# A change to a kernel

A Trainium2 kernel in raw Bass. Each change is traced through the code before it is run; then its result is given, and at the end why.

## The inputs

The reference program's inputs, by name, type and shape:

~~~text
L0_attn_x: float32 [2, 1024, 128]
L0_attn_w_qkv: float32 [384, 128]
L0_attn_w_out: float32 [128, 128]
L0_ffn_gate_W: float32 [128, 8]
L0_ffn_gate_b: float32 [8]
L0_ffn_W1: float32 [8, 128, 256]
L0_ffn_b1: float32 [8, 256]
L0_ffn_W2: float32 [8, 256, 128]
L0_ffn_b2: float32 [8, 128]
L0_ffn_ln_gamma: float32 [128]
L0_ffn_ln_beta: float32 [128]
~~~

## The kernel

This version passes the check below. Parts that the changes do not touch are left out, as marked.

~~~python
import concourse.bass as bass
from concourse import mybir
from contextlib import ExitStack
def preln_block_kernel(nc, x, wqkvT, woT, gateW, gateb, W1, W2, bias, gamma, beta,
                       ident, identb, kconst, qconst, maxsel, prefmask, prefmaskT,
                       headsel, selgrp, upper, onesb, upto, steps, out):
    fp32 = mybir.dt.float32
    bf16 = mybir.dt.bfloat16
    i32 = mybir.dt.int32
    ALU = mybir.AluOpType
    ACT = mybir.ActivationFunctionType
    AX = mybir.AxisListType
    D = 128
    NH, HD = 16, 8
    SEQ = 1024
    W, PRE = 64, 16
    ST = 512
    NS = 4
    NT = ST // 128
    NC = ST // W
    NB = NS // 2
    BT = SEQ // 128
    E, HID = 8, 256
    NBLK = BT + E - 1
    CH = 5
    NCH = NBLK // CH
    NPROD = 6
    ROWS = NPROD * HD
    MROW = ROWS + 1
    NU = NT * 5
    EPS = 1e-5
    SCALE = float(HD) ** -0.5
    XM = 64
    QPUT = [(0, 0, 3, 1), (1, 3, 5, 1), (2, 5, 6, 1)]
    KPUT = [(0, 1, 6, 2), (1, 2, 5, 2), (2, 0, 1, 1)]
    qd = nc.dram_tensor("qstack", [NS, NPROD, HD, NH, ST], bf16).ap()
    kd = nc.dram_tensor("kstack", [NB, NPROD, HD, NH, SEQ], bf16).ap()
    xs = [nc.dram_tensor(f"slots_in{b}", [NBLK * 128, D], fp32).ap() for b in range(NB)]
    ys = [nc.dram_tensor(f"slots_out{i}", [NBLK * 128, D], fp32).ap() for i in range(2 * NB)]
    ctx = ExitStack()
    with ctx:
        def sb(name, shape, dt=fp32):
            return ctx.enter_context(nc.sbuf_tensor(name, shape, dt))
        def sem(name):
            return ctx.enter_context(nc.semaphore(name))
# ... lines 46 to 55 left out
        gam_s = sb("gam_s", [128, D])
        bet_s = sb("bet_s", [128, D])
        id_s = sb("id_s", [128, 128])
        idb_s = sb("idb_s", [128, 128], bf16)
        up_s = sb("up_s", [128, 128], bf16)
        ones_s = sb("ones_s", [128, 128], bf16)
# ... lines 62 to 71 left out
        x_s = sb("x_s", [128, NS, NT, D])
        st6 = sb("st6", [128, NT, 6])
        mv = sb("mv", [128, NT, 2])
        veps = sb("veps", [128, NT])
        rstd = sb("rstd", [128, NT])
# ... lines 77 to 80 left out
        bst = scr[:, :, :].rearrange("p a t -> p (a t)").rearrange("p (t d) -> p t d", d=D)
# ... lines 82 to 87 left out
        yg = parts[:, :, :, :].rearrange("p a j t -> p (a j t)").bitcast(fp32)\
# ... lines 89 to 93 left out
        QS = sb("QS", [128, 2, NH, ST], bf16)
        KS = sb("KS", [128, 2, NH, NC, 2 * W], bf16)
# ... lines 96 to 101 left out
        PG = pgx[:, 0:2 * ST].rearrange("p (g t) -> p g t", g=2)
        xin = pgx[:, :].rearrange("p (a j d) -> p a j d", a=2, j=CH)
        PT = sb("PT", [128, 2, NH, W])
# ... lines 105 to 111 left out
        oT = sb("oT", [128, 2, D])
        xn2 = sb("xn2", [128, NS, NT, D])
        xn2T = kf
        lg = sb("lg", [128, BT, E])
        lg2 = sb("lg2", [128, BT, E])
        tmp8 = sb("tmp8", [128, BT, E])
        pk = sb("pk", [128, BT, 2])
        top = sb("top", [128, 2, BT])
        oh = sb("oh", [128, BT, 2, E])
        ohb = sb("ohb", [128, BT, 2, E], bf16)
        dif = sb("dif", [128, BT, E + 1])
# ... lines 123 to 126 left out
        cnt = sb("cnt", [128, 2 * E])
# ... lines 128 to 142 left out
        yb = ptf[:, 0:2 * CH * D].rearrange("p (a j d) -> p a j d", a=2, j=CH)
        pb = [ctx.enter_context(nc.psum_tensor(f"bank{i}", [128, 512], fp32)) for i in range(2)]
        ring = ctx.enter_context(nc.psum_tensor("ring", [128, 4, 512], fp32))
        pa = [ctx.enter_context(nc.psum_tensor(f"aux{i}", [128, 512], fp32)) for i in range(2)]
# ... lines 147 to 151 left out
            yga_in ygb_in bst_ok yg_used z_ok stats3 rstd3_ok outs_ok out_wr dchain pchain""".split()
        s = {n: sem(n) for n in names}
        block = ctx.enter_context(nc.Block())
        ORDER = ["A0", "A1", "C0", "D0", "E0", "A2", "D1", "E1", "G0", "A3", "D2", "E2", "R0", "D3", "M0",
                 "E3", "G1", "R1", "R2", "M1", "N0", "R3", "N1"]
        GATHERS = ["M0", "M1", "N0", "N1"]
        def run(**stages):
            for st in ORDER:
                if st[0] in stages:
                    stages[st[0]](int(st[1]))
        def psum_read(eng, st):
            k, n = st[0], int(st[1])
            if k == "A":
                eng.wait_ge(s["v_ok"], 2 * (n + 1))
                eng.wait_ge(s["vg_ok"], 2 * (n // 2 + 1))
            if k == "C" or (k == "D" and n + 1 < NS):
                eng.wait_ge(s["mhl"], 2 * (n + 1) + (2 if k == "D" else 0))
            if k == "D":
                eng.wait_ge(s["pt_ok"], NC * (n + 1))
                eng.wait_ge(s["oS_ok"], 4 * (n + 1))
            if k == "E":
                eng.wait_ge(s["x1_ok"], NT * (n + 1))
                eng.wait_ge(s["lg_ok"], n + 1)
            if k == "G":
                eng.wait_ge(s["pos_ok"], n + 1)
            if k == "R":
                for q in ("xT_ok", "hs_ok", "hT_ok", "yb_ok"):
                    eng.wait_ge(s[q], NBLK * (n + 1))
        def stage_before(st):
            i = ORDER.index(st) - 1
            while ORDER[i][0] in "MN":
                i -= 1
            return ORDER[i]
        def rows_stored(eng, i):
            end = NCH * (i + 1)
            eng.wait_ge(s["ys_wr0"], 16 * ((end + 1) // 2))
            eng.wait_ge(s["ys_wr1"], 16 * (end // 2))
        def units_at(c):
            return range(NU * c // NC, NU * (c + 1) // NC)
# ... lines 191 to 193 left out
        def _(sp):
# ... lines 195 to 237 left out
            def maxima(n):
                sp.wait_ge(s["mhl"], 2 * (n + 1))
                sp.dma_start(QS[MROW:MROW + 1, n % 2, :, :], mh[:, :]).then_inc(s["m_in"], 16)
                sp.dma_start(QS[MROW + 1:MROW + 2, n % 2, :, :], ml[:, :]).then_inc(s["m_in"], 16)
            def D_(n):
                if n + 1 < NS:
                    maxima(n + 1)
            def load(K):
                i, k = K // NCH, K % NCH
                sp.wait_ge(s[f"xs_wr{i}"], 16 * BT)
                if K % NCH < 2 and i != 2:
                    sp.wait_ge(s["pv_ok"], NC * min(NS, i + 3))
                if K >= 2:
                    sp.wait_ge(s["xT_ps"], CH * (K - 1))
                sp.dma_start(xin[:, K % 2], xs[i // 2].rearrange("(k j p) d -> k p j d", j=CH, p=128)[k])\
                    .then_inc(s[f"xin_in{K % 2}"], 16)
            def R_(i):
                if i != 2:
                    load(NCH * i)
                    load(NCH * i + 1)
                load(NCH * i + 2)
                for k in range(NCH):
                    K = NCH * i + k
                    sp.wait_ge(s["yb_ok"], CH * (K + 1))
                    sp.dma_start(ys[i].rearrange("(k j p) d -> k p j d", j=CH, p=128)[k], yb[:, K % 2])\
                        .then_inc(s[f"ys_wr{K % 2}"], 16)
                    if i == 1 and k < 2:
                        load(NCH * 2 + k)
            def N_(b):
                for n in (2 * b, 2 * b + 1):
                    sp.wait_ge(s["outs_ok"], n + 1)
                    sp.dma_start(ov[n], xn2[:, n]).then_inc(s["out_wr"], 16)
# ... lines 270 to 272 left out
        def _(pool):
            count = [0]
            def link(ins):
                count[0] += 1
                ins.then_inc(s["pchain"], 1)
                pool.wait_ge(s["pchain"], count[0])
# ... lines 279 to 282 left out
            def inv_std(var_ok, n, done):
                pool.wait_ge(s[var_ok], n + 1)
                link(nc.gpsimd.tensor_scalar(veps[:, :], mv[:, :, 1], EPS, None, ALU.add))
                nc.gpsimd.tensor_tensor(rstd[:, :], veps[:, :], half_s[:, :], ALU.pow).then_inc(s[done], 1)
            def A_(n):
                inv_std("stats", n, "rstd_ok")
                if n == 0:
                    nc.gpsimd.memset(vg[:], 0.0).then_inc(s["vones"], 1)
                    nc.gpsimd.memset(vaug[:], 1.0).then_inc(s["vones"], 1)
                pool.wait_ge(s["qf_ok"], n + 1)
                if n >= 1:
                    pool.wait_ge(s["qd_wr"], 96 * n)
                q = qf[:, n % 2, :]
                link(nc.gpsimd.tensor_copy(qp[:, 0, :], q))
                link(nc.gpsimd.tensor_tensor(qr, q, qp[:, 0, :], ALU.subtract))
                link(nc.gpsimd.tensor_copy(qp[:, 1, :], qr))
                nc.gpsimd.tensor_tensor(qp[:, 2, :], qr, qp[:, 1, :], ALU.subtract)\
                    .then_inc(s["qparts"], 1)
            def E_(n):
                inv_std("stats2", n, "rstd2_ok")
            def scatter(b, r, t, rows):
                nc.gpsimd.indirect_dma_start(
                    out=xs[b], out_offset=bass.IndirectOffsetOnAxis(ap=pos[:, b, t, r:r + 1], axis=0),
                    in_=rows, in_offset=None).then_inc(s[f"xs_wr{2 * b + r}"], 16)
            def G_(b):
                pool.wait_ge(s["pos_ok"], b + 1)
                pool.wait_ge(s["zs_wr"], 16 * NB)
                for t in range(BT):
                    scatter(b, 0, t, xn2[:, 2 * b + t // NT, t % NT, :])
            def gathers(st, b, r):
                q = GATHERS.index(st)
                rows_stored(pool, 2 * b + r)
                if q == 0:
                    pool.wait_ge(s["kd_wr"], 96 * NS)
                    pool.wait_ge(s["qd_wr"], 96 * NS)
                for t in range(BT):
                    if q >= 1 and t % NT == 0:
                        pool.wait_ge(s["yg_used"], 2 * (q - 1) + t // NT + 1)
                    nc.gpsimd.indirect_dma_start(
                        out=yg[:, t, :], out_offset=None, in_=ys[2 * b + r],
                        in_offset=bass.IndirectOffsetOnAxis(ap=pos[:, b, t, r:r + 1], axis=0))\
                        .then_inc(s["yga_in" if t < NT else "ygb_in"], 16)
            def M_(b):
                gathers(f"M{b}", b, 0)
                for t in range(BT):
                    if t % NT == 0:
                        pool.wait_ge(s["bst_ok"], 2 * b + t // NT + 1)
                    scatter(b, 1, t, bst[:, t, :])
            def N_(b):
                gathers(f"N{b}", b, 1)
                for n in (2 * b, 2 * b + 1):
                    inv_std("stats3", n, "rstd3_ok")
            run(A=A_, E=E_, G=G_, M=M_, N=N_)
        @block.scalar
        def _(act):
            cs = [(kc_s[:, :, :], kconst), (qc_s[:, :], qconst), (idb_s[:, :], identb),
# ... lines 339 to 350 left out
            def late_loads():
                for dst, src in fs:
                    act.dma_start(dst, src).then_inc(s["f_in"], 16)
            def A_(n):
# ... lines 355 to 366 left out
                act.wait_ge(s["k_ps"], n + 1)
                if n >= 1:
                    act.wait_ge(s["kparts"], n)
                if n >= 2:
                    act.wait_ge(s["lg_ps"], n - 1)
                nc.scalar.copy(kf[:, :], pa[1][:, :]).then_inc(s["kf_ok"], 1)
                act.wait_ge(s["q_ps"], n + 1)
                if n >= 2:
# ... lines 375 to 386 left out
            def D_(n):
                for g in range(2):
                    act.wait_ge(s["pg_ps"], 2 * n + g + 1)
                    if n >= 1 and g == 0:
                        act.wait_ge(s["pv_ok"], NC * n)
                    if n == 3 and g == 0:
                        act.wait_ge(s["xT_ps"], NBLK)
                    nc.scalar.activation(PG[:, g, :], pa[g][:, :], ACT.Exp).then_inc(s["pg_ok"], 1)
                if n == 3:
                    rows_stored(act, 0)
                for c in range(NC):
                    i = NC * n + c
                    act.wait_ge(s["s2_ps"], i + 1)
                    if i >= 2:
                        act.wait_ge(s["pv_ok"], i - 1)
                    nc.scalar.activation(PT[:, i % 2].rearrange("p (g h) q -> p g (h q)", g=2),
                                         ring[:, 2 * (i % 2):2 * (i % 2) + 2, :], ACT.Exp)\
                        .then_inc(s["pt_ok"], 1)
                    if c % 4 == 0 and c > 0:
                        output(n, c // 4 - 1)
                output(n, 1)
            def output(n, hf):
                act.wait_ge(s["pv_ok"], NC * n + 4 * (hf + 1))
                if n >= 1 and hf == 0:
                    act.wait_ge(s["oT_ps"], NT * n)
                if n == 3 and hf == 0:
                    act.wait_ge(s["y_ps"], NBLK)
                nc.scalar.copy(oS[:, hf, 0:2], pb[0][:, :].rearrange("p (g q) -> p g q", g=2))\
                    .then_inc(s["oS_ok"], 1)
            def E_(n):
                for t in range(NT):
                    i = NT * n + t
                    act.wait_ge(s["o2_ps"], i + 1)
                    if i >= 2:
                        act.wait_ge(s["att_ps"], i - 1)
                    nc.scalar.copy(oT[:, i % 2, :], ring[:, t, 0:D]).then_inc(s["oT_ok"], 1)
                act.wait_ge(s["xn2T_ps"], n + 1)
                if n >= 1:
                    act.wait_ge(s["lg_ps"], n)
                nc.scalar.copy(xn2T[:, :], pa[0][:, :]).then_inc(s["xn2T_ok"], 1)
            def G_(b):
                act.wait_ge(s["dif_ok"], b + 1)
                nc.scalar.activation(ex[:, :, :], dif[:, :, :], ACT.Exp).then_inc(s["ex_ok"], 1)
            def R_(n):
                for st in range(NBLK + 3):
                    j, jy = st - 1, st - 3
                    if 0 <= j < NBLK:
                        i = NBLK * n + j
                        act.wait_ge(s["hm_ps"], i + 1)
                        if i >= 2:
                            act.wait_ge(s["hT_ps"], i - 1)
                        nc.scalar.activation(hs[:, i % 2, :], ring[:, i % 2, 0:HID], ACT.Relu)\
                            .then_inc(s["hs_ok"], 1)
                    if 0 <= jy < NBLK:
                        i = NBLK * n + jy
                        K = NCH * n + jy // CH
                        act.wait_ge(s["y_ps"], i + 1)
                        if K >= 2 and jy % CH == 0:
                            act.wait_ge(s[f"ys_wr{K % 2}"], 16 * (K // 2))
                        nc.scalar.copy(yb[:, K % 2, jy % CH, :], pb[i % 2][:, 0:D]).then_inc(s["yb_ok"], 1)
            run(A=A_, D=D_, E=E_, G=G_, R=R_)
        @block.tensor
        def _(pe):
            mm = nc.tensor.matmul
            def A_(n):
                slot = n % 2
                if n == 0:
                    pe.wait_ge(s["i_in"], 16)
                else:
                    psum_read(pe, stage_before(f"A{n}"))
                pe.wait_ge(s["xn_ok"], NT * (n + 1))
                for t in range(NT):
                    last = nc.tensor.transpose(pa[0][:, t * 128:(t + 1) * 128], xn[:, t, :], id_s[:, :])
                last.then_inc(s["xnT_ps"], 1)
                pe.wait_ge(s["xnT_ok"], n + 1 + n // 2 + 1)
                if n == 0:
                    pe.wait_ge(s["w_in"], 5 * 16)
                xt = xnT[:, slot, XM:XM + ST]
                mm(pa[1][:, :], wqkv_s[:, D:2 * D], xt, start=True, stop=True).then_inc(s["k_ps"], 1)
                mm(pa[0][:, :], wqkv_s[:, 0:D], xt, start=True, stop=True).then_inc(s["q_ps"], 1)
                for k in range(2):
                    pe.wait_ge(s["kf_ok" if k == 0 else "qf_ok"], n + 1)
                    for t in range(NT):
                        c = t * 128 + (XM if k == 0 else 0)
                        last = mm(pa[1 - k][:, t * 128:(t + 1) * 128], xnT[:, slot, c:c + 128],
                                  wqkv_s[:, 2 * D:3 * D], start=True, stop=True)
                    last.then_inc(s["v_ps"], 1)
                if slot == 0:
                    pe.wait_ge(s["xg_ok"], n // 2 + 1)
                    pe.wait_ge(s["v_ok"], 2 * n + 1)
                    mm(pa[1][:, 0:D], xg[:, :, :].rearrange("p a k -> p (a k)"), wqkv_s[:, 2 * D:3 * D],
                       start=True, stop=True).then_inc(s["vg_ps"], 1)
# ... lines 479 to 505 left out
            def turn_maxima(n):
                pe.wait_ge(s["mt_ok"], n + 1)
                for t in range(NT):
                    last = nc.tensor.transpose(pa[0][0:NH, t * 128:(t + 1) * 128], mt[:, t, :], id_s[:, :])
                last.then_inc(s["mT_ps"], 1)
# ... lines 511 to 516 left out
            def D_(n):
# ... lines 518 to 565 left out
                        for u in units_at(c):
                            unit(n + 1, u)
                    values(c)
                if n + 1 < NS:
                    turn_maxima(n + 1)
            def E_(n):
                psum_read(pe, f"D{n}")
                for t in range(NT):
                    i = NT * n + t
                    if t >= 2:
                        pe.wait_ge(s["otok_ok"], i - 1)
# ... lines 577 to 604 left out
                mm(ring[:, i % 4, D:2 * D], oT[:, i % 2, :], wo_s[:, :], start=True, stop=True)\
                    .then_inc(s["att_ps"], 1)
            def G_(b):
                psum_read(pe, stage_before(f"G{b}"))
                pe.wait_ge(s["oh_ok"], b + 1)
                def row(t):
                    return ohb[:, t].rearrange("p r e -> p (r e)")
                C = 2 * E
                mm(pb[0][:, 0:BT * C], up_s[:, :], ohb[:, :, :, :].rearrange("p t r e -> p (t r e)"),
                   start=True, stop=True, skip_group_check=True)
                for t in range(BT - 1):
                    mm(pb[0][:, (t + 1) * C:BT * C].rearrange("p (t c) -> p t c", c=C), ones_s[:, :],
                       row(t)[:, None, :].broadcast_to((128, BT - 1 - t, C)),
                       start=False, stop=True, skip_group_check=True)
                for t in range(BT):
                    last = mm(pb[1][:, 0:C], ones_s[:, :], row(t), start=(t == 0), stop=(t == BT - 1))
                last.then_inc(s["pos_ps"], 1)
            def R_(n):
                psum_read(pe, stage_before(f"R{n}"))
                b, r = n // 2, n % 2
                pe.wait_ge(s["eb_ok"], b + 1)
                if n == 0:
                    pe.wait_ge(s["bp_in"], 48)
# ... lines 628 to 630 left out
                for st in range(NBLK + 3):
                    if st < NBLK:
                        i = NBLK * n + st
                        K = NCH * n + st // CH
# ... lines 635 to 670 left out
        def _(dve):
            v = nc.vector
            count = [0]
            def link(ins):
                count[0] += 1
                ins.then_inc(s["dchain"], 1)
                dve.wait_ge(s["dchain"], count[0])
            def stats(src, n, var_ok):
                for t in range(NT):
                    last = v.bn_stats(st6[:, t, :], src(t))
                link(last)
                for t in range(NT):
                    last = v.bn_aggr(mv[:, t, :], st6[:, t, :])
                last.then_inc(s[var_ok], 1)
            def A_(n):
                if n >= 1:
                    dve.wait_ge(s["xnT_ps"], n)
                    dve.wait_ge(s["qparts"], n)
                if n == 2:
                    dve.wait_ge(s["xn2_ok"], NT * (n - 1))
                if n == 3:
                    dve.wait_ge(s["xn2_ok"], NT * (n - 1))
                if n == 1:
                    dve.wait_ge(s["xn_ok"], NT)
                dve.wait_ge(s[f"x_in{n}"], 16)
                stats(lambda t: x_s[:, n, t, :], n, "stats")
                dve.wait_ge(s["rstd_ok"], n + 1)
                dve.wait_ge(s["stats"], n + 1)
                for t in range(NT):
                    v.tensor_scalar(xn[:, t, :], x_s[:, n, t, :], mv[:, t, 0:1], rstd[:, t:t + 1],
                                    ALU.subtract, ALU.mult).then_inc(s["xn_ok"], 1)
                if n == 0:
                    dve.wait_ge(s["c_in"], 96)
                    for slot in range(2):
                        v.tensor_copy(KS[:, slot].rearrange("p h c k -> p h (c k)"),
# ... lines 706 to 726 left out
                v.tensor_tensor(kp[:, 2, :], kr, kp[:, 1, :], ALU.subtract).then_inc(s["kparts"], 1)
# ... lines 728 to 752 left out
            def maxima(n):
                dve.wait_ge(s["max_ok"], NU * (n + 1))
                v.tensor_tensor(mt[:, :, :], m4[:, :, :], mg[:, :, :], ALU.max).then_inc(s["mt_ok"], 1)
                dve.wait_ge(s["mT_ps"], n + 1)
                if n >= 1:
                    dve.wait_ge(s["m_in"], 32 * n)
                    dve.wait_ge(s["pg_ps"], 2 * n)
                v.tensor_copy(mh[:, :], pa[0][0:NH, :]).then_inc(s["mhl"], 1)
                dve.wait_ge(s["mhl"], 2 * n + 1)
                v.tensor_tensor(ml[:, :], pa[0][0:NH, :], mh[:, :], ALU.subtract).then_inc(s["mhl"], 1)
# ... lines 763 to 766 left out
            def D_(n):
                if n >= 1:
                    dve.wait_ge(s["mt_ok"], n)
                for c in range(NC):
                    if n + 1 < NS:
                        for u in units_at(c):
                            unit_max(n + 1, u)
                    if c % 4 == 3:
                        hf = c // 4
                        dve.wait_ge(s["pv_ok"], NC * n + 4 * (hf + 1))
                        if n >= 1:
                            dve.wait_ge(s["oT_ps"], NT * n)
                        v.tensor_copy(oS[:, hf, 2:4], pb[1][:, :].rearrange("p (g q) -> p g q", g=2))\
                            .then_inc(s["oS_ok"], 1)
                if n + 1 < NS:
                    maxima(n + 1)
            def E_(n):
                for t in range(NT):
# ... lines 785 to 802 left out
                for t in range(NT):
                    v.tensor_scalar(xn2[:, n, t, :], x_s[:, n, t, :], mv[:, t, 0:1], rstd[:, t:t + 1],
                                    ALU.subtract, ALU.mult).then_inc(s["xn2_ok"], 1)
                if n == 0:
                    dve.wait_ge(s["f_in"], 12 * 16)
                dve.wait_ge(s["lg_ps"], n + 1)
                v.tensor_tensor(lg[:, (n % 2) * NT:(n % 2 + 1) * NT, :],
                                pa[1][:, 0:NT * E].rearrange("p (t e) -> p t e", t=NT),
                                gb_s[:, None, :].broadcast_to((128, NT, E)), ALU.add).then_inc(s["lg_ok"], 1)
            def G_(b):
                dve.wait_ge(s["lg_ok"], 2 * (b + 1))
                io = steps_s[:, None, 0:E].broadcast_to((128, BT, E))
                def bc(a):
                    return a[:, :, None].broadcast_to((128, BT, E))
                cur = lg
                for r in range(2):
                    link(v.tensor_reduce(top[:, r, :], cur[:, :, :], AX.X, ALU.max))
                    link(v.tensor_tensor(tmp8[:, :, :], cur[:, :, :], bc(top[:, r, :]), ALU.is_lt))
                    link(v.scalar_tensor_tensor(tmp8[:, :, :], tmp8[:, :, :], 16.0, io, ALU.mult, ALU.add))
                    link(v.tensor_reduce(pk[:, :, r], tmp8[:, :, :], AX.X, ALU.min))
                    link(v.tensor_tensor(oh[:, :, r, :], bc(pk[:, :, r]), io, ALU.is_equal))
                    if r == 0:
                        link(v.scalar_tensor_tensor(lg2[:, :, :], oh[:, :, 0, :], -3.0e38, lg[:, :, :],
                                                    ALU.mult, ALU.add))
                        cur = lg2
                v.tensor_copy(ohb[:, :, :, :], oh[:, :, :, :]).then_inc(s["oh_ok"], 1)
                v.tensor_tensor(dif[:, :, 0:E], lg[:, :, :], bc(top[:, 0, :]), ALU.subtract)
                v.tensor_tensor(dif[:, :, E], top[:, 1, :], top[:, 0, :], ALU.subtract).then_inc(s["dif_ok"], 1)
                dve.wait_ge(s["pos_ps"], b + 1)
                link(v.tensor_copy(cnt[:, :], pb[1][:, 0:2 * E]))
                link(v.scalar_tensor_tensor(cmp_, steps_s[:, None, 0:BT].broadcast_to((128, 2 * E, BT)), 128.0,
                                            cnt[:, :, None].broadcast_to((128, 2 * E, BT)), ALU.mult, ALU.is_lt))
                link(v.tensor_reduce(nblk[:, :, :].rearrange("p r e -> p (r e)"), cmp_, AX.X, ALU.add))
# ... lines 836 to 840 left out
                link(v.tensor_tensor(begb[:, :], endb[:, :, :].rearrange("p r e -> p (r e)"),
                                     nblk[:, :, :].rearrange("p r e -> p (r e)"), ALU.subtract))
                link(v.scalar_tensor_tensor(slot_of, begb[:, None, :].broadcast_to((128, BT, 2 * E)), 128.0,
                                            pb[0][:, 0:BT * 2 * E].rearrange("p (t c) -> p t c", t=BT),
                                            ALU.mult, ALU.add))
                link(v.tensor_tensor(slot_of, slot_of, oh[:, :, :, :].rearrange("p t r e -> p t (r e)"), ALU.mult))
                link(v.tensor_reduce(posf[:, :, :], slot_of.rearrange("p t (r e) -> p t r e", r=2), AX.X, ALU.add))
# ... lines 848 to 857 left out
                link(v.reciprocal(rdn[:, :], dn[:, :]))
                v.tensor_copy(val[:, b, :, 0], rdn[:, :])
                link(v.tensor_tensor(val[:, b, :, 1], ex[:, :, E], rdn[:, :], ALU.mult))
            def R_(n):
                for st in range(NBLK + 2):
                    if st < NBLK:
                        i = NBLK * n + st
                        dve.wait_ge(s["xT_ps"], i + 1)
                        if i >= 2:
                            dve.wait_ge(s["hm_ps"], i - 1)
                        v.tensor_copy(xT[:, i % 2, :], pa[i % 2][:, 0:128]).then_inc(s["xT_ok"], 1)
                    if st >= 2:
                        i = NBLK * n + st - 2
                        dve.wait_ge(s["hT_ps"], i + 1)
                        if i >= 2:
                            dve.wait_ge(s["y_ps"], i - 1)
                        v.tensor_copy(hT[:, i % 2, :], ring[:, 2 + i % 2, 0:HID]).then_inc(s["hT_ok"], 1)
            def rows_in(q, hf):
                dve.wait_ge(s["yga_in" if hf == 0 else "ygb_in"], 16 * NT * (q + 1))
            def weigh(b, r, hf):
                for t in range(NT):
                    k = hf * NT + t
                    last = v.scalar_tensor_tensor(xn2[:, 2 * b + hf, t, :], yg[:, k, :], val[:, b, k, r:r + 1],
                                                  xn2[:, 2 * b + hf, t, :], ALU.mult, ALU.add)
                return last
            def M_(b):
                for hf in range(2):
                    rows_in(GATHERS.index(f"M{b}"), hf)
                    v.scalar_tensor_tensor(bst[:, hf * NT:(hf + 1) * NT, :], yg[:, hf * NT:(hf + 1) * NT, :], 0.5,
                                           xn2[:, 2 * b + hf], ALU.mult, ALU.add).then_inc(s["bst_ok"], 1)
                for hf in range(2):
                    dve.wait_ge(s["bst_ok"], 2 * b + hf + 1)
                    weigh(b, 0, hf).then_inc(s["yg_used"], 1)
            def N_(b):
                q = GATHERS.index(f"N{b}")
                for hf in range(2):
                    n = 2 * b + hf
                    rows_in(q, hf)
                    dve.wait_ge(s["yg_used"], 2 * q + hf)
                    weigh(b, 1, hf).then_inc(s["yg_used"], 1)
                    dve.wait_ge(s["yg_used"], 2 * q + hf + 1)
                    z = xn2[:, n]
                    stats(lambda t: z[:, t, :], n, "stats3")
                    dve.wait_ge(s["rstd3_ok"], n + 1)
                    dve.wait_ge(s["stats3"], n + 1)
                    for t in range(NT):
                        last = v.tensor_scalar(z[:, t, :], z[:, t, :], mv[:, t, 0:1], rstd[:, t:t + 1],
                                               ALU.subtract, ALU.mult)
                    link(last)
                    link(v.tensor_tensor(z, z, gam_s[:, None, :].broadcast_to((128, NT, D)), ALU.mult))
                    link(v.tensor_tensor(z, z, bet_s[:, None, :].broadcast_to((128, NT, D)), ALU.add))
                    v.tensor_tensor(z, z, x_s[:, n], ALU.add).then_inc(s["outs_ok"], 1)
            run(A=A_, C=C_, D=D_, E=E_, G=G_, R=R_, M=M_, N=N_)
_WEIGHTS = ["L0_attn_x", "L0_attn_w_qkv", "L0_attn_w_out", "L0_ffn_gate_W", "L0_ffn_gate_b", "L0_ffn_W1",
            "L0_ffn_b1", "L0_ffn_W2", "L0_ffn_b2", "L0_ffn_ln_gamma", "L0_ffn_ln_beta"]
def _constants(np, bf16):
    D, NH, HD, W, PRE, ST, E = 128, 16, 8, 64, 16, 512, 8
    BIG = -(2.0 ** 100)
    col = np.arange(ST) % W
    row = np.arange(W)[:, None]
# ... lines 918 to 932 left out
    after = np.where(k > q, BIG, 0.0).astype(np.float32)
    prefmask = np.tile(after, (1, NH))
    prefmaskT = np.tile(np.where(q < PRE, after, 0.0), (1, 8))
# ... lines 936 to 946 left out
def kernel(**inputs):
# ... lines 948 to 962 left out
    args = [nc.dram_tensor("in_" + n, v.shape, mybir.dt.from_np(v.dtype), kind="ExternalInput").ap()
            for n, v in arrays.items()]
    out = nc.dram_tensor("out_0", (2048, 128), mybir.dt.float32, kind="ExternalOutput").ap()
# ... lines 966 to 969 left out
~~~

## The check

Each version is built for the chip and then run in the instruction-level simulator with its race detector on. The run must end, and the outputs must be finite and agree with the reference within bounds. A version can fail by a data race, a semaphore race, a deadlock, NaN or inf, wrong values, a read of memory that it has not written, or a refusal by the build. The simulator fills memory that was never written with NaN and refuses most reads of bytes that still belong to an earlier tile.

## Change 1, to the kernel above

~~~diff
--- before.py
+++ after.py
@@ -112,7 +112,7 @@
         oT = sb("oT", [128, 2, D])
         xn2 = sb("xn2", [128, NS, NT, D])
         xn2T = kf
-        lg = sb("lg", [128, BT, E])
+        lg = sb("lg", [128, NB, BT, E])
         lg2 = sb("lg2", [128, BT, E])
         tmp8 = sb("tmp8", [128, BT, E])
         pk = sb("pk", [128, BT, 2])
@@ -152,21 +152,21 @@
             yga_in ygb_in bst_ok yg_used z_ok stats3 rstd3_ok outs_ok out_wr dchain pchain""".split()
         s = {n: sem(n) for n in names}
         block = ctx.enter_context(nc.Block())
-        ORDER = ["A0", "A1", "C0", "D0", "E0", "A2", "D1", "E1", "G0", "A3", "D2", "E2", "R0", "D3", "M0",
-                 "E3", "G1", "R1", "R2", "M1", "N0", "R3", "N1"]
+        ORDER = ["L0", "A0", "L1", "A1", "L2", "C0", "D0", "A2", "E0", "L3", "D1", "A3", "E1", "D2", "E2",
+                 "D3", "E3", "G1", "R0", "M0", "R1", "M1", "R2", "N0", "R3", "N1"]
         GATHERS = ["M0", "M1", "N0", "N1"]
         def run(**stages):
             for st in ORDER:
                 if st[0] in stages:
                     stages[st[0]](int(st[1]))
-        def psum_read(eng, st):
+        def psum_read(eng, st, aux_only=False):
             k, n = st[0], int(st[1])
             if k == "A":
                 eng.wait_ge(s["v_ok"], 2 * (n + 1))
                 eng.wait_ge(s["vg_ok"], 2 * (n // 2 + 1))
             if k == "C" or (k == "D" and n + 1 < NS):
                 eng.wait_ge(s["mhl"], 2 * (n + 1) + (2 if k == "D" else 0))
-            if k == "D":
+            if k == "D" and not aux_only:
                 eng.wait_ge(s["pt_ok"], NC * (n + 1))
                 eng.wait_ge(s["oS_ok"], 4 * (n + 1))
             if k == "E":
@@ -179,9 +179,11 @@
                     eng.wait_ge(s[q], NBLK * (n + 1))
         def stage_before(st):
             i = ORDER.index(st) - 1
-            while ORDER[i][0] in "MN":
+            while ORDER[i][0] in "LMN":
                 i -= 1
             return ORDER[i]
+        def done(kind, st):
+            return sum(q[0] == kind for q in ORDER[:ORDER.index(st)])
         def rows_stored(eng, i):
             end = NCH * (i + 1)
             eng.wait_ge(s["ys_wr0"], 16 * ((end + 1) // 2))
@@ -242,27 +244,16 @@
             def D_(n):
                 if n + 1 < NS:
                     maxima(n + 1)
-            def load(K):
-                i, k = K // NCH, K % NCH
-                sp.wait_ge(s[f"xs_wr{i}"], 16 * BT)
-                if K % NCH < 2 and i != 2:
-                    sp.wait_ge(s["pv_ok"], NC * min(NS, i + 3))
-                if K >= 2:
-                    sp.wait_ge(s["xT_ps"], CH * (K - 1))
-                sp.dma_start(xin[:, K % 2], xs[i // 2].rearrange("(k j p) d -> k p j d", j=CH, p=128)[k])\
-                    .then_inc(s[f"xin_in{K % 2}"], 16)
             def R_(i):
-                if i != 2:
-                    load(NCH * i)
-                    load(NCH * i + 1)
-                load(NCH * i + 2)
                 for k in range(NCH):
                     K = NCH * i + k
-                    sp.wait_ge(s["yb_ok"], CH * (K + 1))
-                    sp.dma_start(ys[i].rearrange("(k j p) d -> k p j d", j=CH, p=128)[k], yb[:, K % 2])\
-                        .then_inc(s[f"ys_wr{K % 2}"], 16)
-                    if i == 1 and k < 2:
-                        load(NCH * 2 + k)
+                    sp.wait_ge(s[f"xs_wr{i}"], 16 * BT)
+                    if K < 2:
+                        sp.wait_ge(s["pv_ok"], NC * NS)
+                    else:
+                        sp.wait_ge(s["xT_ps"], CH * (K - 1))
+                    sp.dma_start(xin[:, K % 2], xs[i % NB].rearrange("(k j p) d -> k p j d", j=CH, p=128)[k])\
+                        .then_inc(s[f"xin_in{K % 2}"], 16)
             def N_(b):
                 for n in (2 * b, 2 * b + 1):
                     sp.wait_ge(s["outs_ok"], n + 1)
@@ -284,11 +275,12 @@
                 pool.wait_ge(s[var_ok], n + 1)
                 link(nc.gpsimd.tensor_scalar(veps[:, :], mv[:, :, 1], EPS, None, ALU.add))
                 nc.gpsimd.tensor_tensor(rstd[:, :], veps[:, :], half_s[:, :], ALU.pow).then_inc(s[done], 1)
-            def A_(n):
+            def L_(n):
                 inv_std("stats", n, "rstd_ok")
                 if n == 0:
                     nc.gpsimd.memset(vg[:], 0.0).then_inc(s["vones"], 1)
                     nc.gpsimd.memset(vaug[:], 1.0).then_inc(s["vones"], 1)
+            def A_(n):
                 pool.wait_ge(s["qf_ok"], n + 1)
                 if n >= 1:
                     pool.wait_ge(s["qd_wr"], 96 * n)
@@ -303,7 +295,7 @@
             def scatter(b, r, t, rows):
                 nc.gpsimd.indirect_dma_start(
                     out=xs[b], out_offset=bass.IndirectOffsetOnAxis(ap=pos[:, b, t, r:r + 1], axis=0),
-                    in_=rows, in_offset=None).then_inc(s[f"xs_wr{2 * b + r}"], 16)
+                    in_=rows, in_offset=None).then_inc(s[f"xs_wr{NB * r + b}"], 16)
             def G_(b):
                 pool.wait_ge(s["pos_ok"], b + 1)
                 pool.wait_ge(s["zs_wr"], 16 * NB)
@@ -311,7 +303,7 @@
                     scatter(b, 0, t, xn2[:, 2 * b + t // NT, t % NT, :])
             def gathers(st, b, r):
                 q = GATHERS.index(st)
-                rows_stored(pool, 2 * b + r)
+                rows_stored(pool, NB * r + b)
                 if q == 0:
                     pool.wait_ge(s["kd_wr"], 96 * NS)
                     pool.wait_ge(s["qd_wr"], 96 * NS)
@@ -319,7 +311,7 @@
                     if q >= 1 and t % NT == 0:
                         pool.wait_ge(s["yg_used"], 2 * (q - 1) + t // NT + 1)
                     nc.gpsimd.indirect_dma_start(
-                        out=yg[:, t, :], out_offset=None, in_=ys[2 * b + r],
+                        out=yg[:, t, :], out_offset=None, in_=ys[NB * r + b],
                         in_offset=bass.IndirectOffsetOnAxis(ap=pos[:, b, t, r:r + 1], axis=0))\
                         .then_inc(s["yga_in" if t < NT else "ygb_in"], 16)
             def M_(b):
@@ -332,7 +324,10 @@
                 gathers(f"N{b}", b, 1)
                 for n in (2 * b, 2 * b + 1):
                     inv_std("stats3", n, "rstd3_ok")
-            run(A=A_, E=E_, G=G_, M=M_, N=N_)
+            def D_(n):
+                if n == NS - 1:
+                    G_(0)
+            run(L=L_, A=A_, D=D_, E=E_, G=G_, M=M_, N=N_)
         @block.scalar
         def _(act):
             cs = [(kc_s[:, :, :], kconst), (qc_s[:, :], qconst), (idb_s[:, :], identb),
@@ -367,8 +362,8 @@
                 act.wait_ge(s["k_ps"], n + 1)
                 if n >= 1:
                     act.wait_ge(s["kparts"], n)
-                if n >= 2:
-                    act.wait_ge(s["lg_ps"], n - 1)
+                if done("E", f"A{n}"):
+                    act.wait_ge(s["lg_ps"], done("E", f"A{n}"))
                 nc.scalar.copy(kf[:, :], pa[1][:, :]).then_inc(s["kf_ok"], 1)
                 act.wait_ge(s["q_ps"], n + 1)
                 if n >= 2:
@@ -389,11 +384,7 @@
                     act.wait_ge(s["pg_ps"], 2 * n + g + 1)
                     if n >= 1 and g == 0:
                         act.wait_ge(s["pv_ok"], NC * n)
-                    if n == 3 and g == 0:
-                        act.wait_ge(s["xT_ps"], NBLK)
                     nc.scalar.activation(PG[:, g, :], pa[g][:, :], ACT.Exp).then_inc(s["pg_ok"], 1)
-                if n == 3:
-                    rows_stored(act, 0)
                 for c in range(NC):
                     i = NC * n + c
                     act.wait_ge(s["s2_ps"], i + 1)
@@ -404,13 +395,13 @@
                         .then_inc(s["pt_ok"], 1)
                     if c % 4 == 0 and c > 0:
                         output(n, c // 4 - 1)
+                        if n == NS - 1:
+                            G_(0)
                 output(n, 1)
             def output(n, hf):
                 act.wait_ge(s["pv_ok"], NC * n + 4 * (hf + 1))
                 if n >= 1 and hf == 0:
                     act.wait_ge(s["oT_ps"], NT * n)
-                if n == 3 and hf == 0:
-                    act.wait_ge(s["y_ps"], NBLK)
                 nc.scalar.copy(oS[:, hf, 0:2], pb[0][:, :].rearrange("p (g q) -> p g q", g=2))\
                     .then_inc(s["oS_ok"], 1)
             def E_(n):
@@ -423,6 +414,7 @@
                 act.wait_ge(s["xn2T_ps"], n + 1)
                 if n >= 1:
                     act.wait_ge(s["lg_ps"], n)
+                act.wait_ge(s["kparts"], done("A", f"E{n}"))
                 nc.scalar.copy(xn2T[:, :], pa[0][:, :]).then_inc(s["xn2T_ok"], 1)
             def G_(b):
                 act.wait_ge(s["dif_ok"], b + 1)
@@ -444,6 +436,10 @@
                         if K >= 2 and jy % CH == 0:
                             act.wait_ge(s[f"ys_wr{K % 2}"], 16 * (K // 2))
                         nc.scalar.copy(yb[:, K % 2, jy % CH, :], pb[i % 2][:, 0:D]).then_inc(s["yb_ok"], 1)
+                        if jy % CH == CH - 1:
+                            act.wait_ge(s["yb_ok"], CH * (K + 1))
+                            act.dma_start(ys[n].rearrange("(k j p) d -> k p j d", j=CH, p=128)[K % NCH],
+                                          yb[:, K % 2]).then_inc(s[f"ys_wr{K % 2}"], 16)
             run(A=A_, D=D_, E=E_, G=G_, R=R_)
         @block.tensor
         def _(pe):
@@ -453,7 +449,7 @@
                 if n == 0:
                     pe.wait_ge(s["i_in"], 16)
                 else:
-                    psum_read(pe, stage_before(f"A{n}"))
+                    psum_read(pe, stage_before(f"A{n}"), aux_only=True)
                 pe.wait_ge(s["xn_ok"], NT * (n + 1))
                 for t in range(NT):
                     last = nc.tensor.transpose(pa[0][:, t * 128:(t + 1) * 128], xn[:, t, :], id_s[:, :])
@@ -566,10 +562,14 @@
                         for u in units_at(c):
                             unit(n + 1, u)
                     values(c)
+                    if n == NS - 1 and c == 3:
+                        G_(0)
                 if n + 1 < NS:
                     turn_maxima(n + 1)
             def E_(n):
                 psum_read(pe, f"D{n}")
+                if stage_before(f"E{n}") != f"D{n}":
+                    psum_read(pe, stage_before(f"E{n}"))
                 for t in range(NT):
                     i = NT * n + t
                     if t >= 2:
@@ -605,23 +605,24 @@
                 mm(ring[:, i % 4, D:2 * D], oT[:, i % 2, :], wo_s[:, :], start=True, stop=True)\
                     .then_inc(s["att_ps"], 1)
             def G_(b):
-                psum_read(pe, stage_before(f"G{b}"))
+                if b == 1:
+                    psum_read(pe, "E3")
                 pe.wait_ge(s["oh_ok"], b + 1)
                 def row(t):
                     return ohb[:, t].rearrange("p r e -> p (r e)")
                 C = 2 * E
-                mm(pb[0][:, 0:BT * C], up_s[:, :], ohb[:, :, :, :].rearrange("p t r e -> p (t r e)"),
+                mm(pa[0][:, 0:BT * C], up_s[:, :], ohb[:, :, :, :].rearrange("p t r e -> p (t r e)"),
                    start=True, stop=True, skip_group_check=True)
                 for t in range(BT - 1):
-                    mm(pb[0][:, (t + 1) * C:BT * C].rearrange("p (t c) -> p t c", c=C), ones_s[:, :],
+                    mm(pa[0][:, (t + 1) * C:BT * C].rearrange("p (t c) -> p t c", c=C), ones_s[:, :],
                        row(t)[:, None, :].broadcast_to((128, BT - 1 - t, C)),
                        start=False, stop=True, skip_group_check=True)
                 for t in range(BT):
-                    last = mm(pb[1][:, 0:C], ones_s[:, :], row(t), start=(t == 0), stop=(t == BT - 1))
+                    last = mm(pa[1][:, 0:C], ones_s[:, :], row(t), start=(t == 0), stop=(t == BT - 1))
                 last.then_inc(s["pos_ps"], 1)
             def R_(n):
                 psum_read(pe, stage_before(f"R{n}"))
-                b, r = n // 2, n % 2
+                r, b = n // NB, n % NB
                 pe.wait_ge(s["eb_ok"], b + 1)
                 if n == 0:
                     pe.wait_ge(s["bp_in"], 48)
@@ -675,23 +676,20 @@
                 count[0] += 1
                 ins.then_inc(s["dchain"], 1)
                 dve.wait_ge(s["dchain"], count[0])
+            normed = []
             def stats(src, n, var_ok):
+                for name, value in normed:
+                    dve.wait_ge(s[name], value)
                 for t in range(NT):
                     last = v.bn_stats(st6[:, t, :], src(t))
                 link(last)
                 for t in range(NT):
                     last = v.bn_aggr(mv[:, t, :], st6[:, t, :])
                 last.then_inc(s[var_ok], 1)
-            def A_(n):
+            def L_(n):
                 if n >= 1:
                     dve.wait_ge(s["xnT_ps"], n)
                     dve.wait_ge(s["qparts"], n)
-                if n == 2:
-                    dve.wait_ge(s["xn2_ok"], NT * (n - 1))
-                if n == 3:
-                    dve.wait_ge(s["xn2_ok"], NT * (n - 1))
-                if n == 1:
-                    dve.wait_ge(s["xn_ok"], NT)
                 dve.wait_ge(s[f"x_in{n}"], 16)
                 stats(lambda t: x_s[:, n, t, :], n, "stats")
                 dve.wait_ge(s["rstd_ok"], n + 1)
@@ -699,6 +697,8 @@
                 for t in range(NT):
                     v.tensor_scalar(xn[:, t, :], x_s[:, n, t, :], mv[:, t, 0:1], rstd[:, t:t + 1],
                                     ALU.subtract, ALU.mult).then_inc(s["xn_ok"], 1)
+                normed[:] = [("xn_ok", NT * (n + 1))]
+            def A_(n):
                 if n == 0:
                     dve.wait_ge(s["c_in"], 96)
                     for slot in range(2):
@@ -767,6 +767,8 @@
             def D_(n):
                 if n >= 1:
                     dve.wait_ge(s["mt_ok"], n)
+                if n == NS - 1:
+                    select(0)
                 for c in range(NC):
                     if n + 1 < NS:
                         for u in units_at(c):
@@ -778,6 +780,8 @@
                             dve.wait_ge(s["oT_ps"], NT * n)
                         v.tensor_copy(oS[:, hf, 2:4], pb[1][:, :].rearrange("p (g q) -> p g q", g=2))\
                             .then_inc(s["oS_ok"], 1)
+                        if n == NS - 1 and hf == 0:
+                            place(0)
                 if n + 1 < NS:
                     maxima(n + 1)
             def E_(n):
@@ -803,33 +807,35 @@
                 for t in range(NT):
                     v.tensor_scalar(xn2[:, n, t, :], x_s[:, n, t, :], mv[:, t, 0:1], rstd[:, t:t + 1],
                                     ALU.subtract, ALU.mult).then_inc(s["xn2_ok"], 1)
+                normed[:] = [("xn2_ok", NT * (n + 1))]
                 if n == 0:
                     dve.wait_ge(s["f_in"], 12 * 16)
                 dve.wait_ge(s["lg_ps"], n + 1)
-                v.tensor_tensor(lg[:, (n % 2) * NT:(n % 2 + 1) * NT, :],
+                v.tensor_tensor(lg[:, n // 2, (n % 2) * NT:(n % 2 + 1) * NT, :],
                                 pa[1][:, 0:NT * E].rearrange("p (t e) -> p t e", t=NT),
                                 gb_s[:, None, :].broadcast_to((128, NT, E)), ALU.add).then_inc(s["lg_ok"], 1)
-            def G_(b):
+            def select(b):
                 dve.wait_ge(s["lg_ok"], 2 * (b + 1))
                 io = steps_s[:, None, 0:E].broadcast_to((128, BT, E))
                 def bc(a):
                     return a[:, :, None].broadcast_to((128, BT, E))
-                cur = lg
+                cur = lg[:, b]
                 for r in range(2):
-                    link(v.tensor_reduce(top[:, r, :], cur[:, :, :], AX.X, ALU.max))
-                    link(v.tensor_tensor(tmp8[:, :, :], cur[:, :, :], bc(top[:, r, :]), ALU.is_lt))
+                    link(v.tensor_reduce(top[:, r, :], cur, AX.X, ALU.max))
+                    link(v.tensor_tensor(tmp8[:, :, :], cur, bc(top[:, r, :]), ALU.is_lt))
                     link(v.scalar_tensor_tensor(tmp8[:, :, :], tmp8[:, :, :], 16.0, io, ALU.mult, ALU.add))
                     link(v.tensor_reduce(pk[:, :, r], tmp8[:, :, :], AX.X, ALU.min))
                     link(v.tensor_tensor(oh[:, :, r, :], bc(pk[:, :, r]), io, ALU.is_equal))
                     if r == 0:
-                        link(v.scalar_tensor_tensor(lg2[:, :, :], oh[:, :, 0, :], -3.0e38, lg[:, :, :],
+                        link(v.scalar_tensor_tensor(lg2[:, :, :], oh[:, :, 0, :], -3.0e38, lg[:, b],
                                                     ALU.mult, ALU.add))
-                        cur = lg2
+                        cur = lg2[:, :, :]
                 v.tensor_copy(ohb[:, :, :, :], oh[:, :, :, :]).then_inc(s["oh_ok"], 1)
-                v.tensor_tensor(dif[:, :, 0:E], lg[:, :, :], bc(top[:, 0, :]), ALU.subtract)
+                v.tensor_tensor(dif[:, :, 0:E], lg[:, b], bc(top[:, 0, :]), ALU.subtract)
                 v.tensor_tensor(dif[:, :, E], top[:, 1, :], top[:, 0, :], ALU.subtract).then_inc(s["dif_ok"], 1)
+            def place(b):
                 dve.wait_ge(s["pos_ps"], b + 1)
-                link(v.tensor_copy(cnt[:, :], pb[1][:, 0:2 * E]))
+                link(v.tensor_copy(cnt[:, :], pa[1][:, 0:2 * E]))
                 link(v.scalar_tensor_tensor(cmp_, steps_s[:, None, 0:BT].broadcast_to((128, 2 * E, BT)), 128.0,
                                             cnt[:, :, None].broadcast_to((128, 2 * E, BT)), ALU.mult, ALU.is_lt))
                 link(v.tensor_reduce(nblk[:, :, :].rearrange("p r e -> p (r e)"), cmp_, AX.X, ALU.add))
@@ -841,7 +847,7 @@
                 link(v.tensor_tensor(begb[:, :], endb[:, :, :].rearrange("p r e -> p (r e)"),
                                      nblk[:, :, :].rearrange("p r e -> p (r e)"), ALU.subtract))
                 link(v.scalar_tensor_tensor(slot_of, begb[:, None, :].broadcast_to((128, BT, 2 * E)), 128.0,
-                                            pb[0][:, 0:BT * 2 * E].rearrange("p (t c) -> p t c", t=BT),
+                                            pa[0][:, 0:BT * 2 * E].rearrange("p (t c) -> p t c", t=BT),
                                             ALU.mult, ALU.add))
                 link(v.tensor_tensor(slot_of, slot_of, oh[:, :, :, :].rearrange("p t r e -> p t (r e)"), ALU.mult))
                 link(v.tensor_reduce(posf[:, :, :], slot_of.rearrange("p t (r e) -> p t r e", r=2), AX.X, ALU.add))
@@ -858,6 +864,9 @@
                 link(v.reciprocal(rdn[:, :], dn[:, :]))
                 v.tensor_copy(val[:, b, :, 0], rdn[:, :])
                 link(v.tensor_tensor(val[:, b, :, 1], ex[:, :, E], rdn[:, :], ALU.mult))
+            def G_(b):
+                select(b)
+                place(b)
             def R_(n):
                 for st in range(NBLK + 2):
                     if st < NBLK:
@@ -872,6 +881,12 @@
                         if i >= 2:
                             dve.wait_ge(s["y_ps"], i - 1)
                         v.tensor_copy(hT[:, i % 2, :], ring[:, 2 + i % 2, 0:HID]).then_inc(s["hT_ok"], 1)
+                    if n in (1, 2) and st in (8, 10):
+                        boost(n - 1, (st - 8) // 2)
+                    if n in (1, 2) and st in (12, 14):
+                        weigh_first(n - 1, (st - 12) // 2)
+                    if n == 3 and st in (8, 12):
+                        finish(0, (st - 8) // 4)
             def rows_in(q, hf):
                 dve.wait_ge(s["yga_in" if hf == 0 else "ygb_in"], 16 * NT * (q + 1))
             def weigh(b, r, hf):
@@ -880,34 +895,38 @@
                     last = v.scalar_tensor_tensor(xn2[:, 2 * b + hf, t, :], yg[:, k, :], val[:, b, k, r:r + 1],
                                                   xn2[:, 2 * b + hf, t, :], ALU.mult, ALU.add)
                 return last
-            def M_(b):
-                for hf in range(2):
-                    rows_in(GATHERS.index(f"M{b}"), hf)
-                    v.scalar_tensor_tensor(bst[:, hf * NT:(hf + 1) * NT, :], yg[:, hf * NT:(hf + 1) * NT, :], 0.5,
-                                           xn2[:, 2 * b + hf], ALU.mult, ALU.add).then_inc(s["bst_ok"], 1)
-                for hf in range(2):
-                    dve.wait_ge(s["bst_ok"], 2 * b + hf + 1)
-                    weigh(b, 0, hf).then_inc(s["yg_used"], 1)
+            def boost(b, hf):
+                rows_in(GATHERS.index(f"M{b}"), hf)
+                if b == 1:
+                    dve.wait_ge(s["xs_wr2"], 16 * BT)
+                v.scalar_tensor_tensor(bst[:, hf * NT:(hf + 1) * NT, :], yg[:, hf * NT:(hf + 1) * NT, :], 0.5,
+                                       xn2[:, 2 * b + hf], ALU.mult, ALU.add).then_inc(s["bst_ok"], 1)
+            def weigh_first(b, hf):
+                dve.wait_ge(s["bst_ok"], 2 * b + hf + 1)
+                weigh(b, 0, hf).then_inc(s["yg_used"], 1)
+            def finish(b, hf):
+                q, n = GATHERS.index(f"N{b}"), 2 * b + hf
+                rows_in(q, hf)
+                dve.wait_ge(s["yg_used"], 2 * q + hf)
+                weigh(b, 1, hf).then_inc(s["yg_used"], 1)
+                dve.wait_ge(s["yg_used"], 2 * q + hf + 1)
+                z = xn2[:, n]
+                stats(lambda t: z[:, t, :], n, "stats3")
+                dve.wait_ge(s["rstd3_ok"], n + 1)
+                dve.wait_ge(s["stats3"], n + 1)
+                for t in range(NT):
+                    last = v.tensor_scalar(z[:, t, :], z[:, t, :], mv[:, t, 0:1], rstd[:, t:t + 1],
+                                           ALU.subtract, ALU.mult)
+                link(last)
+                link(v.tensor_tensor(z, z, gam_s[:, None, :].broadcast_to((128, NT, D)), ALU.mult))
+                link(v.tensor_tensor(z, z, bet_s[:, None, :].broadcast_to((128, NT, D)), ALU.add))
+                v.tensor_tensor(z, z, x_s[:, n], ALU.add).then_inc(s["outs_ok"], 1)
+                normed[:] = [("outs_ok", n + 1)]
             def N_(b):
-                q = GATHERS.index(f"N{b}")
-                for hf in range(2):
-                    n = 2 * b + hf
-                    rows_in(q, hf)
-                    dve.wait_ge(s["yg_used"], 2 * q + hf)
-                    weigh(b, 1, hf).then_inc(s["yg_used"], 1)
-                    dve.wait_ge(s["yg_used"], 2 * q + hf + 1)
-                    z = xn2[:, n]
-                    stats(lambda t: z[:, t, :], n, "stats3")
-                    dve.wait_ge(s["rstd3_ok"], n + 1)
-                    dve.wait_ge(s["stats3"], n + 1)
-                    for t in range(NT):
-                        last = v.tensor_scalar(z[:, t, :], z[:, t, :], mv[:, t, 0:1], rstd[:, t:t + 1],
-                                               ALU.subtract, ALU.mult)
-                    link(last)
-                    link(v.tensor_tensor(z, z, gam_s[:, None, :].broadcast_to((128, NT, D)), ALU.mult))
-                    link(v.tensor_tensor(z, z, bet_s[:, None, :].broadcast_to((128, NT, D)), ALU.add))
-                    v.tensor_tensor(z, z, x_s[:, n], ALU.add).then_inc(s["outs_ok"], 1)
-            run(A=A_, C=C_, D=D_, E=E_, G=G_, R=R_, M=M_, N=N_)
+                if b == 1:
+                    finish(1, 0)
+                    finish(1, 1)
+            run(L=L_, A=A_, C=C_, D=D_, E=E_, G=G_, R=R_, N=N_)
 _WEIGHTS = ["L0_attn_x", "L0_attn_w_qkv", "L0_attn_w_out", "L0_ffn_gate_W", "L0_ffn_gate_b", "L0_ffn_W1",
             "L0_ffn_b1", "L0_ffn_W2", "L0_ffn_b2", "L0_ffn_ln_gamma", "L0_ffn_ln_beta"]
 def _constants(np, bf16):
~~~

### Trace

1. The hunks in order.
- `lg` becomes `[128, NB, BT, E]`.
- `ORDER` is rewritten with `L` stages; `psum_read` gains `aux_only`; `stage_before` skips L; `done` is new.
- SP: `load` goes. `R_` issues three xin loads per stage from `xs[i % NB]`, with no stores. `N_` is untouched.
- - Pool: `A_` splits into `L_` and `A_`; `xs_wr`/`ys` indices become `NB*r+b`; `D_(3)` runs `G_(0)`.
- ACT: kf/xn2T waits change; `G_(0)` sits in D3; two D3 waits go; yb stores are issued here.
- PE: `G_` uses `pa` instead of `pb`, and `G_(0)` sits in D3 after c = 3; `E_` has an extra `psum_read`; `r, b` are swapped.
- DVE: `normed` waits in `stats`; `L_`; `select`/`place`; `boost`, `weigh_first` and `finish` are spread through `R_`.

2. `lg` grows by 256 bytes per partition. The writer `lg[:, n // 2, (n % 2) * NT:...]` puts n = 0,1 in half 0 and n = 2,3 in half 1. `select(b)` waits `lg_ok` at 2(b+1), so each half is written before it is read; E2 writes the other half from `select(0)`.

3. rstd, mv and st6 are shared by L and E. DVE order is L0, L1, L2, E0, L3, E1, E2, E3. Could L2's normalisation still be reading mv when E0 computes statistics? `normed` then holds `("xn_ok", 12)`, and `stats` waits on it (the hidden part of `E_` is taken to call it). L3 waits xn2_ok 4, E1 waits xn_ok 16, E2 waits xn2_ok 8, and E3 waits xn2_ok 12. Pool meets these stages in the same relative order, so `inv_std` matches.

4. kf and xn2T are one buffer. On ACT, A2 now precedes E0. E0 waits `kparts` at `done("A","E0")` = 3, so the K parts of A2 are out of kf. A3 has `done("E","A3")` = 1 and waits lg_ps 1, so the gate matmul of E0 has read xn2T. E1 waits kparts 4 and lg_ps 1. The shared buffer is ordered.

5. PE A2 follows D0 with `aux_only=True`: only mhl ≥ 4 is waited for, which covers pa[0]. A uses pa, while the omitted waits concern ring and pb. E0 then calls `psum_read` for D0 in full (pt_ok 8, oS_ok 4) and for A2 (v_ok 6, vg_ok 4). Ring and pb are covered before E0 writes ring.

6. `G_(0)` inside D3. DVE runs `select(0)` before the loop, raising oh_ok and dif_ok to 1. PE after `values(3)` waits oh_ok 1, writes pa[0] and pa[1], and raises pos_ps. DVE at c = 3 copies oS, then `place(0)` waits pos_ps 1. ACT at c = 4 waits dif_ok 1. No cycle appears: PE `G_(0)` needs only select, and ACT needs only select plus pv_ok 28. The next pa write, in E3, waits oS_ok 16; DVE's final oS copy comes after `place(0)`, whose reads of pa are linked. That closes the pa reuse. Whether PE waits pg_ok before `G_(0)` lies in left-out lines (values, scores).

7. G1 waits x1_ok 16 and lg_ok 4, after which pa[0] and pa[1] have been read. R0 waits pos_ok 2. R1, R2 and R3 skip M and N and wait on R0, R1 and R2 respectively. The banks are ordered.

8. Slot indices. R0..R3 are (b0,r0), (b1,r0), (b0,r1), (b1,r1). Scatter raises `xs_wr{NB*r+b}`, and SP waits `xs_wr{i}` and reads `xs[i % NB]`: i = 2 reads xs[0] after scatter(0,1). Gathers read `ys[NB*r+b]`: M0 0, M1 1, N0 2, N1 3. These agree.

9. xin overlays PG. K = 0,1 wait pv_ok 32. K = 2 waits xT_ps 5, K = 3 waits 10, K = 11 waits 50: the block two back has been consumed. ACT's stores wait yb_ok 5(K+1), and the slot's next writer waits ys_wr 16·(K//2): K = 2 waits 16, K = 11 waits 80, equal to the earlier stores of that slot. The Trainium skill's DMA page warns against sharing one completion semaphore among in-flight transfers; here the earlier store is awaited before the slot is refilled.

10. yg and bst. M1's gathers wait yg_used 1 and 2, from `weigh_first(0, 0/1)` in R1 at st 12 and 14. `boost(1)` waits xs_wr2 128 before overwriting bst. N0's gathers wait 3 and 4, raised in R2. `finish(0,0)` waits yg_used 4 and raises it to 5. Counts are consistent.

11. Progress of R1 and R2. R1 st 8 waits for M0's gathers, which need ys[0] from the finished R0. R2's loads wait xs_wr2, from M0's scatter after bst_ok 1,2 raised in R1 st 8 and 10. R2's `boost(1)` needs ys[1]. All causes lie in earlier stages, so both advance.

12. Progress of R3, on every engine that sees N0 first. `ORDER` ends "R2", "N0", "R3", "N1". DVE's `N_(0)` now does nothing, since its work moved into R3: `if n == 3 and st in (8, 12): finish(0, (st - 8) // 4)`. Pool's `N_(0)` gathers, then waits stats3 1; nothing in R3's first blocks needs Pool beyond the M1 scatters issued earlier. SP is different. Its unchanged `N_(0)` runs `sp.wait_ge(s["outs_ok"], n + 1)` for n = 0, then n = 1. Who raises outs_ok to 1? Only `v.tensor_tensor(z, z, x_s[:, n], ALU.add).then_inc(s["outs_ok"], 1)` at the end of `finish(0, 0)`, in DVE R3 at st = 8.

13. Can DVE reach st = 8 of R3 first? At st = 0, i = 45, it runs `dve.wait_ge(s["xT_ps"], 46)`; xT_ps 46 needs PE to transpose the first R3 block from xin K = 9. The load of K = 9 exists only in SP's `R_(3)`: `R_(i)` now covers K = NCH·i to NCH·i+2, so R2 ends with K = 8. SP takes `R_(3)` after `N_(0)`.

14. The cycle: SP waits outs_ok 1; DVE must finish st 0 to 7 of R3; PE needs xin K = 9; SP has not issued it. In the old kernel DVE's `N_` body stood at N0, before R3, so SP's wait was satisfiable. One suspicion against this: SP's stage call is in the left-out lines 270 to 272. `N_` takes one block number and has the stage-name form that `run` dispatches, and an untouched call would follow `ORDER`. Only a call made outside `run` would escape.

15. The remaining end: `finish(1, 0)` and `finish(1, 1)` stand in DVE N1, after R3, and SP's `N_(1)` comes last, so that pair would be sound. The earlier steps left no data race in the printed lines. The fault met first is the SP wait for outs_ok 1 ahead of R3's loads, which holds on every schedule. The forecast is a hang after R2, with SP, PE, DVE and ACT all stopped.

Verdict before the run: it deadlocks (chance of passing: 6 in 100).

### Result

The version deadlocked.

~~~text
DeadlockException: Deadlock detected!
simulate(): machine quiescent with 9 timeline(s) still parked — deadlock:
  Core 0: PE waits for SP, SP waits for DVE, DVE waits for PE.
  Core 0: PE is stuck at I-5093 (EventSemaphore, just before kernel.py:640): xin_in1 (Sem173) is 64 and must be >= 80. SP I-221 (DMACopy, kernel.py:255) would add 16, but comes 3 instructions after I-216, where SP is stuck; 1 more instruction would add to it.
  Core 0: SP is stuck at I-216 (DMACopy, kernel.py:260): outs_ok (Sem191) is 0 and must be >= 1. DVE I-6698 (TensorTensor, kernel.py:923) would add 1, but comes 53 instructions after I-6623, where DVE is stuck; 3 more instructions would add to it.
  Core 0: DVE is stuck at I-6623 (EventSemaphore, just before kernel.py:877): xT_ps (Sem174) is 45 and must be >= 46. PE I-5094 (Matmult, kernel.py:640) would add 1, but comes 1 instruction after I-5093, where PE is stuck; 14 more instructions would add to it.
  Core 0: ACT is stuck at I-1063 (EventSemaphore, just before kernel.py:430): hm_ps (Sem176) is 45 and must be >= 46. PE I-5108 (Matmult, kernel.py:649) would add 1, but comes 7 instructions after I-5093, where PE is stuck; 14 more instructions would add to it.
  Core 0: PL is stuck at I-497 (TensorScalarPtr, kernel.py:276): stats3 (Sem189) is 0 and must be >= 1. DVE I-6686 (BNStatsAggregate, kernel.py:687) would add 1, but comes 
~~~

## Trying a fix

Steps 12 to 14 found it: SP I-216 needs outs_ok 1, DVE waits for xT_ps 46, and PE for xin_in1 80. A repair can let SP issue R3's loads first. `ORDER` is where N0 precedes R3; moving N0 leaves Pool's sequence unchanged, and DVE's `N_(0)` is empty.

~~~diff
--- before.py
+++ after.py
@@ -154,5 +154,5 @@
         block = ctx.enter_context(nc.Block())
         ORDER = ["L0", "A0", "L1", "A1", "L2", "C0", "D0", "A2", "E0", "L3", "D1", "A3", "E1", "D2", "E2",
-                 "D3", "E3", "G1", "R0", "M0", "R1", "M1", "R2", "N0", "R3", "N1"]
+                 "D3", "E3", "G1", "R0", "M0", "R1", "M1", "R2", "R3", "N0", "N1"]
         GATHERS = ["M0", "M1", "N0", "N1"]
         def run(**stages):
~~~

SP issues K = 9 to 11 before waiting for outs_ok, so PE can raise xT_ps and DVE can reach `finish(0, 0)`. Pool has no R stage and still issues N0's gathers after M1, which needs only R2's stores. `stage_before` skips N. The increments of outs_ok and out_wr keep their totals. The risk is a race or wrong values in `finish`, which the hang hid; its printed waits look complete. Chance of passing: 88 in 100.

The patched version passed the check.

The run confirms that N0 after R3 removes the hang, with no race or wrong value found; it was not run on a chip. It cures the fault, and the output stores of N0 gain no condition that they lacked: K = 11 needs xT_ps 50, which DVE needs before st = 8 anyway. The forecast's "needs only R2's stores" is false of N0's gathers: they also wait for yg_used 3 and 4.

## Why change 1 failed

A wait on one engine's queue must not stand ahead of work that its own increment needs. The rule comes from the queue order that `ORDER` gives each engine. Before the change DVE's `N_` body stood at N0, ahead of R3, so `outs_ok` rose without any R3 load.

On a chip the same waits could never be met. The Trainium skill on debugging hangs names an unsatisfiable set of semaphore waits as a cause, so the hang would be real (not run).

The trace in hindsight. Steps 12 to 14 decided it, and they hold. Step 1's "two D3 waits go" counts only those written in ACT's `D_`; the `y_ps` wait in `output` at n = 3, which also runs in D3, goes too. Step 6's "ACT needs only select plus pv_ok 28" is too short: before its `G_(0)` ACT also waits for s2_ps 29 at c = 4 and for oT_ps 12 in `output(3, 0)`. Step 14 rested on SP's left-out stage call following `ORDER`; the result bears that out, since SP is stuck at the outs_ok wait ahead of its next loads. Step 3 took the hidden part of `E_` to call `stats`, and step 6 left the `pg_ok` wait to left-out lines. The patched version keeps those lines and passes in the simulator. The runs showed no second fault.

To carry over. When work moves from one stage into another on one engine, check every other engine's wait on its semaphore in the shared stage order. A wait left at the old stage must not precede, on its own queue, any work that the new stage needs before it can raise that semaphore.
